# A change to a kernel

A Trainium2 kernel in raw Bass. Each change is traced through the code before it is run; then its result is given, and at the end why.

## The inputs

The reference program's inputs, by name, type and shape:

~~~text
x: float32 [4, 512, 256]
ctx_1024: float32 [4, 512, 256]
g_xattn: float32 [2]
g_ffn: float32 [2]
L0_ffn_gate_w: float32 [32, 256]
L0_ffn_expert_gate: float32 [32, 128, 256]
L0_ffn_expert_up: float32 [32, 128, 256]
L0_ffn_expert_down: float32 [32, 256, 128]
L0_ffn_shared_gate_w: float32 [128, 256]
L0_ffn_shared_up_w: float32 [128, 256]
L0_ffn_shared_down_w: float32 [256, 128]
L1_xattn_w_sim: float32 [768]
L1_xattn_b_sim: float32 [1]
L1_xattn_W_qv: float32 [1024, 256]
L1_xattn_b_qv: float32 [256]
L1_ffn_gate_w: float32 [8, 256]
L1_ffn_gate_bias: float32 [8]
L1_ffn_w1: float32 [8, 256, 256]
L1_ffn_w3: float32 [8, 256, 256]
L1_ffn_w2: float32 [8, 256, 256]
L1_ffn_sw1: float32 [512, 256]
L1_ffn_sw3: float32 [512, 256]
L1_ffn_sw2: float32 [256, 512]
~~~

## The kernel

This version passes the check below. Parts that the changes do not touch are left out, as marked.

~~~python
from contextlib import ExitStack
import concourse.bass as bass
from concourse import mybir
P = 128
BATCH, SEQ, DIM = 4, 512, 256
TOKENS = BATCH * SEQ
TILES = TOKENS // P
TPB = SEQ // P
CH = DIM // P
HEADS, HD = 16, 16
PAIRS = HEADS // 2
BAND = 64
WIN = P + 2 * BAND
# ... lines 14 to 20 left out
FF = 128
WCOLS = 2 * CH * FF + DIM
# ... lines 23 to 40 left out
def gated_xattn_moe_kernel(nc, x_in, kt_in, v_in, ctx_in, ctxt_in, consts_in, gates_in, rw0_in, w0_in,
                           wsim_in, w1row_in, bsim_in, wqv_in, bqv_in, rw1_in, rbias1_in, w1_in, out):
    ctx = ExitStack()
    with ctx:
        def sb(name, shape, dt, scope=ctx):
            return scope.enter_context(nc.sbuf_tensor(name, shape, dt))
        def sem(name):
            return ctx.enter_context(nc.semaphore(name))
        bank = [ctx.enter_context(nc.psum_tensor(f"bank{i}", [P, 512], F32)) for i in range(8)]
        x = sb("x", [P, TILES, DIM], F32)
        consts = sb("consts", [P, P + 2 + TPB * WIN], F32)
        ident = consts[:, 0:P]
        head_mask = consts[:, P:P + 2]
        band_f32 = consts[:, P + 2:P + 2 + TPB * WIN]
        gates = sb("gates", [P, 4], F32)
        tg = sb("tg", [P, 4], F32)
        stats = sb("stats", [P, TILES, 6], F32)
        meanvar = sb("meanvar", [P, TILES, 2], F32)
        varp = sb("varp", [P, TILES], F32)
        minus_half = sb("minus_half", [P, TPB], F32)
        rstd = sb("rstd", [P, TILES], F32)
        a0 = ExitStack()
        kst = sb("kst", [P, PAIRS, KCOLS], F32R, a0)
        kraw = sb("kraw", [P, 2, 896], F32, a0)
        khl0 = sb("khl0", [P, 2, 2, P + WIN], F32R, a0)
        khl1 = sb("khl1", [P, 2, 2, 896], F32R, a0)
        v3 = sb("v3", [P, VTILES, HEADS, VW], BF16, a0)
        vraw = sb("vraw", [P, 2, 5, DIM], F32, a0)
        band = sb("band", [P, TILES, WIN], BF16, a0)
        identb = sb("identb", [P, P], BF16, a0)
        qf = sb("qf", [P, 2, DIM], F32, a0)
        qn = sb("qn", [P, 2, PAIRS, 4, 32], F32R, a0)
        qst = sb("qst", [P, PAIRS, P], F32R, a0)
        qm = sb("qm", [P, 2, 2, PAIRS, P], F32R, a0)
        nmax = sb("nmax", [P, 4, 2], F32, a0)
        prob = sb("prob", [P, 4, 2, WIN], F32, a0)
        pth = sb("pth", [P, 4, 2, WIN], F16, a0)
        ptl = sb("ptl", [P, 4, 2, WIN], F16, a0)
        rden = sb("rden", [P, 2, PAIRS], F32, a0)
        rdeng = sb("rdeng", [P, 2, PAIRS], F32, a0)
        osum = sb("osum", [P, 2, PAIRS, HD], F32, a0)
        a0.close()
        xn = sb("xn", [P, TILES, DIM], F32)
        rt = ExitStack()
        xh = sb("xh", [P, CH, TOKENS], F32R, rt)
        xl = sb("xl", [P, CH, TOKENS], F32R, rt)
        wraw = sb("wraw", [P, 2, WCOLS], F32, rt)
        wh = sb("wh", [P, 2, WCOLS], F32R, rt)
        wl = sb("wl", [P, 2, WCOLS], F32R, rt)
        sil = sb("sil", [P, 2, 512], F32, rt)
        hid = sb("hid", [P, 2, 512], F32, rt)
        hidh = sb("hidh", [P, 2, 512], F32R, rt)
        hidl = sb("hidl", [P, 2, 512], F32R, rt)
        cw = sb("cw", [P, TILES, NB0], F32, rt)
        rraw = sb("rraw", [P, CH, E0], F32, rt)
        rwhl = sb("rwhl", [P, CH, 2 * E0], F32R, rt)
        rbias = sb("rbias", [P, E1], F32, rt)
        lgl = sb("lgl", [P, TILES, E0], F32, rt)
        lg = sb("lg", [P, TILES, E0], F32, rt)
        sc = sb("sc", [P, TILES, E0], F32, rt)
        msc = sb("msc", [P, TILES, E0], F32, rt)
        rep = sb("rep", [P, TILES, E0], F32, rt)
        selw = sb("selw", [P, TILES, E0], F32, rt)
        gs = sb("gs", [P, TILES, 8], F32, rt)
        rank = sb("rank", [P, TILES, 8], F32, rt)
        cmp = sb("cmp", [P, TILES, 8], F32, rt)
        top8 = sb("top8", [P, TILES, 8], F32, rt)
        rsum = sb("rsum", [P, TILES], F32, rt)
        rrec = sb("rrec", [P, TILES], F32, rt)
        rmx = sb("rmx", [P, TILES], F32, rt)
        rt.close()
        a1 = ExitStack()
        craw = sb("craw", [P, CH, SEQ], F32, a1)
        ctxh = sb("ctxh", [P, CH, SEQ], F32R, a1)
        ctxl = sb("ctxl", [P, CH, SEQ], F32R, a1)
        traw = sb("traw", [P, TPB, DIM], F32, a1)
        tokh = sb("tokh", [P, TPB, DIM], F32R, a1)
        tokl = sb("tokl", [P, TPB, DIM], F32R, a1)
        enc = sb("enc", [P, 3, CH, SEQ], F32, a1)
        ench = sb("ench", [P, 3, CH, SEQ], F32R, a1)
        encl = sb("encl", [P, 3, CH, SEQ], F32R, a1)
# ... lines 122 to 128 stand in the diff
        hql = sb("hql", [P, CH, SEQ], F32R, a1)
        prod = sb("prod", [P, CH, SEQ], F32, a1)
        prodh = sb("prodh", [P, CH, SEQ], F32R, a1)
        prodl = sb("prodl", [P, CH, SEQ], F32R, a1)
        wqv = sb("wqv", [P, 4 * CH, DIM], F32, a1)
        wqh = sb("wqh", [P, 3 * CH, DIM], F32R, a1)
        wql = sb("wql", [P, 3 * CH, DIM], F32R, a1)
        w14 = sb("w14", [P, CH, DIM], F32, a1)
        wsim = sb("wsim", [P, 2, CH], F32, a1)
        w1row = sb("w1row", [P, DIM], F32, a1)
        bqv = sb("bqv", [P, DIM], F32, a1)
        bqvg = sb("bqvg", [P, DIM], F32, a1)
        bsim = sb("bsim", [P, 1], F32, a1)
        junk = sb("junk", [P, DIM], F32, a1)
        rterm = sb("rterm", [P, TPB], F32, a1)
        nm1 = sb("nm1", [P, TPB], F32, a1)
        den1 = sb("den1", [P, TPB], F32, a1)
        rd1 = sb("rd1", [P, TPB], F32, a1)
        msim = sb("msim", [P, TPB], F32, a1)
        mx1 = sb("mx1", [P, 1], F32, a1)
        gmx1 = sb("gmx1", [P, 1], F32, a1)
        ngmx1 = sb("ngmx1", [P, 1], F32, a1)
        eb = sb("eb", [P, TPB], F32, a1)
        ebs = sb("ebs", [P, 1], F32, a1)
        ebt = sb("ebt", [P, 1], F32, a1)
        ebr = sb("ebr", [P, 1], F32, a1)
        batt = sb("batt", [P, TPB], F32, a1)
        hbar = sb("hbar", [P, CH], F32, a1)
        a1.close()
        s_const = sem("const_loaded")
        s_bandf = sem("band_loaded")
        s_gates = sem("gates_loaded")
        s_x = [sem(f"x_loaded{b}") for b in range(BATCH)]
        s_kraw = sem("kraw_loaded")
        s_vraw = [sem(f"vraw_loaded{i}") for i in range(2)]
        s_tg = sem("tanh_ready")
        s_band = sem("band_ready")
        s_identb = sem("identb_ready")
        s_ln = [sem(f"ln_stats{i}") for i in range(4)]
        s_lnp = [sem(f"ln_rsqrt{i}") for i in range(4)]
        s_fill = sem("pool_filled")
        s_khi = sem("k_hi")
        s_klo = sem("k_lo")
        s_kst0 = [sem(f"k_stacked0_{g}_") for g in range(4)]
        s_kst = [None] + [sem(f"k_stacked{i}") for i in (1, 2)]
        s_va = sem("v_parts_act")
        s_vd = sem("v_parts_dve")
        s_qn = sem("q_hi")
        s_ql = sem("q_lo")
        s_tq = sem("q_transposed")
        s_qst = sem("q_stacked")
        s_qm = sem("q_masked")
        s_s = sem("scores_ready")
        s_nm = sem("max_ready")
        s_p = sem("probs_ready")
        s_pt = sem("probs_transposed")
        s_pth = sem("pt_hi")
        s_ptl = sem("pt_lo")
        s_pv = sem("pv_done")
        s_rr = sem("rden_ready")
        s_o = sem("o_summed")
        s_os = sem("o_scaled")
        s_xa = sem("x_attended")
        class Moe:
            def __init__(self, n):
                def s(name):
                    return sem(f"{name}{n}")
                self.rload = s("router_loaded")
                self.rhi = s("router_hi")
                self.rlo = s("router_lo")
                self.xn = s("xn_ready")
                self.tr = s("xn_transposed")
                self.xh = s("xh_ready")
                self.xl = s("xl_ready")
# ... lines 203 to 219 left out
        s_a1 = {n: sem("a1_" + n) for n in (
            "par", "bq", "wq", "wqs", "wq2", "ctx_t", "ctx", "chi", "clo", "thi", "tlo", "xn", "tr", "enc", "ehi", "elo",
            "a", "ahi", "alo", "r", "sim", "nm", "p", "rd", "pn", "pt", "pth", "ptl", "msim", "mx", "gmx", "ngmx", "eb", "ebt",
# ... lines 223 to 229 left out
        def s_bank(k, par):
            return bank[TURN_BANKS[(10 * par + S_TURN[k]) % 4]]
        def q_bank(h, par):
            return bank[TURN_BANKS[(10 * par + Q_TURN[h]) % 4]]
# ... lines 234 to 241 left out
        def q_transpose(pe, t, h, par, to):
            pe.wait_ge(s_ql, t + 1)
            for j in range(4):
                src = f32(qn[:, par, 4 * h + j].rearrange("p a b -> p (a b)"))
                mm = pe.transpose(to[:, j * P:(j + 1) * P], src, ident)
            mm.then_inc(s_tq, 1)
        def attention_tensor(pe):
            pe.wait_ge(s_const, 16)
            for h in range(2):
                q_transpose(pe, 0, h, 0, bank[TURN_BANKS[2 + h]])
            def step(t, k, par, last):
                u = 8 * t + k
                if not last:
# ... lines 255 to 268 left out
                    for hh in range(2):
                        ks = kst[:, k, 128 * t:128 * t + WIN] if isinstance(t, int) else kst[:, k, bass.ds(128 * t, WIN)]
                        mm = pe.matmul(sp[:, hh * WIN:(hh + 1) * WIN], qm[:, par, hh, k, :], ks,
                                       start=False, stop=True, skip_group_check=True)
                    mm.then_inc(s_s, 1)
# ... lines 274 to 276 left out
                if late(u, 3) and not (isinstance(u, int) and u - 3 >= UNITS):
# ... lines 278 to 280 left out
                    for hh in range(2):
                        for kb in range(2):
                            mm = pe.transpose(bank[2 + (k + 1) % 2][:, hh * WIN + kb * P:hh * WIN + kb * P + P],
                                              prob[:, (k + 1) % 4, hh, kb * P:(kb + 1) * P], ident)
                    mm.then_inc(s_pt, 1)
                if late(u, 5):
# ... lines 287 to 295 left out
                    for hh in range(2):
                        head = 2 * kk + hh
                        o = bank[6 + kk // 4][:, (head % 8) * VW:(head % 8 + 1) * VW]
                        n = 0
                        for kb in range(2):
# ... lines 301 to 304 left out
                            for part in (pth, ptl):
                                mm = pe.matmul(o, part[:, (k + 3) % 4, hh, kb * P:(kb + 1) * P], vv,
                                               start=(n == 0), stop=(n == 3))
                                n += 1
                    mm.then_inc(s_pv, 1)
# ... lines 310 to 360 left out
        def attention_scalar(act):
            k_hi(0)
            act.wait_ge(s_gates, 16)
            nc.scalar.activation(tg[:, :], gates[:, :], ACT.Tanh).then_inc(s_tg, 1)
            v_act(0, 0)
            q_stack(act, 0, 0, bank[TURN_BANKS[2]])
            q_stack(act, 0, 1, bank[TURN_BANKS[3]])
            k_hi(1)
            def step(t, k, par, last):
                u = 8 * t + k
                if late(u, 3) and not (isinstance(u, int) and u - 3 >= UNITS):
# ... lines 372 to 374 left out
                    nc.scalar.activation(pth[:, (k + 1) % 4], bank[2 + (k + 1) % 2][:, :].rearrange("p (a b) -> p a b", a=2),
# ... lines 376 to 381 left out
                for hh in range(2):
                    e = nc.scalar.activation(prob[:, k % 4, hh, :], s_bank(k, par)[:, hh * WIN:(hh + 1) * WIN], ACT.Exp,
                                             bias=nmax[:, k % 4, hh:hh + 1])
# ... lines 385 to 405 left out
        def attention_vector(dve):
# ... lines 407 to 420 left out
            def o_sum(t, h):
# ... lines 422 to 425 left out
                ov = bank[6 + h][:, 0:8 * VW].rearrange("p (a b) -> p a b", a=8)
# ... lines 427 to 430 left out
                nc.vector.tensor_scalar(rdeng[:, h, :], rden[:, h, :], tg[:, 0:1], None, ALU.mult).then_inc(s_o, 1)
# ... lines 432 to 441 left out
            def step(t, k, par, last):
# ... lines 443 to 457 left out
                if late(u, 4) and not (isinstance(u, int) and u - 4 >= UNITS):
                    dve.wait_ge(s_pth, u - 3)
                    nc.vector.tensor_tensor(ptl[:, k % 4], bank[2 + k % 2][:, :].rearrange("p (a b) -> p a b", a=2),
# ... lines 461 to 558 left out
        def ln_norm(dve, n, b, ready):
            dve.wait_ge(s_lnp[n], 2 * b + 2)
            for t in range(TPB * b, TPB * b + TPB):
                op = nc.vector.tensor_scalar(xn[:, t, :], x[:, t, :], meanvar[:, t, 0:1], rstd[:, t:t + 1],
                                             ALU.subtract, ALU.mult)
            op.then_inc(ready, 1)
        def moe_prep_tensor(pe, L, m):
            ne = (E0, E1)[L]
            def transposes(b):
                pe.wait_ge(m.xn, b + 1)
                if b >= 2:
                    pe.wait_ge(m.xl, 2 * (b - 1))
                for c in range(CH):
                    for j in range(TPB):
                        mm = pe.transpose(bank[2 * (b % 2) + c][:, j * P:(j + 1) * P],
                                          xn[:, TPB * b + j, c * P:(c + 1) * P], ident)
                    mm.then_inc(m.tr, 1)
            def logits(b):
                pe.wait_ge(m.xl, 2 * (b + 1))
                for t in range(TPB * b, TPB * b + TPB):
                    lo = bank[4 + t // 8][:, (t % 8) * 2 * ne:(t % 8 + 1) * 2 * ne]
                    n = 0
                    for c in range(CH):
                        for part in (xh, xl):
                            mm = pe.matmul(lo, part[:, c, t * P:(t + 1) * P], rwhl[:, c, 0:2 * ne],
                                           start=(n == 0), stop=(n == 3))
                            n += 1
                mm.then_inc(m.lg, 1)
# ... lines 587 to 592 left out
        def moe_tensor(pe, L, m, nb):
            def gate_up(v, b, par):
# ... lines 595 to 600 left out
                for half, ready in ((0, m.gate), (1, m.up)):
                    if half == 1 and late(v, 2):
                        pe.wait_ge(m.h, v - 1)
                    o = bank[2 * half + vp]
                    n = 0
                    for c in range(CH):
                        w = slice((CH * half + c) * FF, (CH * half + c + 1) * FF)
                        for wp, xp in ((wh, xh), (wh, xl), (wl, xh)):
                            mm = pe.matmul(o[:, :], wp[:, par, w], xp[:, c, b * SEQ:(b + 1) * SEQ],
                                           start=(n == 0), stop=(n == 5))
                            n += 1
                    mm.then_inc(ready, 1)
            def down(v, b, par):
# ... lines 614 to 619 left out
                for j in range(TPB):
                    o = bank[4 + 2 * vp + j // 2][:, (j % 2) * DIM:(j % 2 + 1) * DIM]
                    n = 0
                    for hp, wp in ((hidh, wh), (hidh, wl), (hidl, wh)):
                        mm = pe.matmul(o, hp[:, vp, j * P:(j + 1) * P], wp[:, par, 2 * CH * FF:WCOLS],
                                       start=(n == 0), stop=(n == 2))
                        n += 1
                mm.then_inc(m.y, 1)
# ... lines 628 to 642 left out
        def moe_scalar(act, L, m, nb):
# ... lines 644 to 648 left out
            def step(v, b):
# ... lines 650 to 653 left out
                nc.scalar.activation(sil[:, vp], bank[vp][:, :], ACT.Silu).then_inc(m.sil, 1)
# ... lines 655 to 672 left out
        def moe_vector(dve, L, m, nb, routing):
            def add(v, e, b):
# ... lines 675 to 678 left out
                for j in range(TPB):
                    t = TPB * b + j
                    w = cw[:, t, e:e + 1] if isinstance(e, int) else cw[:, t, bass.ds(e, 1)]
                    op = nc.vector.scalar_tensor_tensor(
                        out=x[:, t, :], in0=bank[4 + 2 * vp + j // 2][:, (j % 2) * DIM:(j % 2 + 1) * DIM],
                        scalar=w, in1=x[:, t, :], op0=ALU.mult, op1=ALU.add)
                op.then_inc(m.acc, 1)
            def step(v, e, b):
# ... lines 687 to 691 left out
                nc.vector.tensor_tensor(hid[:, vp], sil[:, vp], bank[2 + vp][:, :], ALU.mult).then_inc(m.h, 1)
# ... lines 693 to 732 left out
        def moe_prep_vector(dve, L, m):
            n = 1 + 2 * L
            ne = (E0, E1)[L]
            if L == 0:
                ln_norm(dve, n, 0, m.xn)
# ... lines 738 to 741 left out
            for b in range(BATCH):
                if b + 1 < BATCH and (L == 0 or b + 1 == BATCH - 1):
                    ln_norm(dve, n, b + 1, m.xn)
                for c in range(CH):
                    dve.wait_ge(m.xh, 2 * b + c + 1)
                    cols = slice(b * SEQ, (b + 1) * SEQ)
                    nc.vector.tensor_tensor(xl[:, c, cols], bank[2 * (b % 2) + c][:, :], f32(xh[:, c, cols]),
                                            ALU.subtract).then_inc(m.xl, 1)
        def moe_prep_scalar(act, L, m):
# ... lines 751 to 753 left out
            for b in range(BATCH):
                for c in range(CH):
                    act.wait_ge(m.tr, 2 * b + c + 1)
                    nc.scalar.activation(xh[:, c, b * SEQ:(b + 1) * SEQ], bank[2 * (b % 2) + c][:, :],
                                         ACT.Copy).then_inc(m.xh, 1)
            act.wait_ge(m.lg, BATCH)
            for h in range(2):
                lv = bank[4 + h][:, 0:8 * 2 * ne].rearrange("p (t e) -> p t e", t=8)
# ... lines 762 to 780 left out
        def logits_sum(dve, link, m, ne):
            dve.wait_ge(m.lgl, 1)
            for h in range(2):
                lv = bank[4 + h][:, 0:8 * 2 * ne].rearrange("p (t e) -> p t e", t=8)
# ... lines 785 to 790 left out
        def route0_vector(dve, m):
# ... lines 792 to 795 left out
            link(nc.vector.tensor_scalar(cw[:, :, 0:SH0], cw[:, :, 0:SH0], tg[:, 2:3], None, ALU.mult))
# ... lines 797 to 804 left out
                                             ALU.mult))
                for t in range(TILES):
                    op = nc.vector.max(top8[:, t, :], msc[:, t, :])
                link(op)
            def chosen():
                for t in range(TILES):
                    op = nc.vector.match_replace(out=rep[:, t, :], in_to_replace=top8[:, t, :], in_values=msc[:, t, :],
                                                 imm_value=-1.0)
                link(op)
                link(nc.vector.tensor_tensor(selw[:, :, :], rep[:, :, :], msc[:, :, :], ALU.not_equal))
            def weights():
                link(nc.vector.tensor_tensor(selw[:, :, :], selw[:, :, :], msc[:, :, :], ALU.mult))
                link(nc.vector.tensor_reduce(rsum[:, :], selw[:, :, :], AX_X, ALU.add))
                link(nc.vector.tensor_scalar(rsum[:, :], rsum[:, :], 1e-12, None, ALU.max))
                link(nc.vector.reciprocal(rrec[:, :], rsum[:, :]))
                link(nc.vector.tensor_scalar(rrec[:, :], rrec[:, :], tg[:, 2:3], None, ALU.mult))
                link(nc.vector.tensor_tensor(cw[:, :, SH0:NB0], selw[:, :, :], over_experts(rrec[:, :], E0), ALU.mult))
            return groups, candidates, chosen, weights
        def route0_scalar(act, m):
            act.wait_ge(m.lgl, 2)
            nc.scalar.activation(sc[:, :, :], lg[:, :, :], ACT.Sigmoid).then_inc(m.ra, 1)
        def route1_vector(dve, m):
            link = Chain(dve, m.rs)
            logits_sum(dve, link, m, E1)
            link(nc.vector.tensor_reduce(rmx[:, :], lg[:, :, 0:E1], AX_X, ALU.max))
            link(nc.vector.tensor_tensor(msc[:, :, 0:E1], lg[:, :, 0:E1], over_experts(rmx[:, :], E1), ALU.subtract))
            link(nc.vector.memset(cw[:, :, 0:SH1], 1.0))
            link(nc.vector.tensor_scalar(cw[:, :, 0:SH1], cw[:, :, 0:SH1], tg[:, 3:4], None, ALU.mult))
            def softmax():
                dve.wait_ge(m.ra, 1)
                link(nc.vector.tensor_reduce(rsum[:, :], rep[:, :, 0:E1], AX_X, ALU.add))
                link(nc.vector.reciprocal(rrec[:, :], rsum[:, :]))
                link(nc.vector.tensor_tensor(sc[:, :, 0:E1], rep[:, :, 0:E1], over_experts(rrec[:, :], E1), ALU.mult))
                link(nc.vector.tensor_tensor(gs[:, :, :], sc[:, :, 0:E1],
                                             rbias[:, :].unsqueeze(1).broadcast_to([P, TILES, E1]), ALU.add))
            def order():
                ranks(link, gs)
            def weights():
                link(nc.vector.tensor_scalar(cmp[:, :, :], rank[:, :, :], float(TOP1) - 0.5, None, ALU.is_lt))
                link(nc.vector.tensor_tensor(selw[:, :, 0:E1], cmp[:, :, :], sc[:, :, 0:E1], ALU.mult))
                link(nc.vector.tensor_scalar(selw[:, :, 0:E1], selw[:, :, 0:E1], tg[:, 3:4], None, ALU.mult))
            def spread():
                link(nc.vector.tensor_copy(cw[:, :, SH1:NB1].rearrange("p t (e k) -> p t e k", k=2),
                                           selw[:, :, 0:E1].unsqueeze(3).broadcast_to([P, TILES, E1, 2])))
            return softmax, order, weights, spread
        def route1_scalar(act, m):
            act.wait_ge(m.rs, 2)
            nc.scalar.activation(rep[:, :, 0:E1], msc[:, :, 0:E1], ACT.Exp).then_inc(m.ra, 1)
        A = s_a1
        def sync_a1(sp):
            sp.wait_ge(moe[0].acc, 4 * NB0)
            for b in range(BATCH):
                if b:
                    sp.wait_ge(A["clo"], b)
                sp.dma_start(craw[:, :, :], ctxt_in[:, :, b * SEQ:(b + 1) * SEQ]).then_inc(A["ctx_t"], 16)
                if b:
                    sp.wait_ge(A["tlo"], b)
                sp.dma_start(traw[:, :, :], ctx_in[:, b * TPB:(b + 1) * TPB, :]).then_inc(A["ctx"], 16)
                if b == 0:
                    sp.dma_start(wsim[:, :, :], wsim_in).then_inc(A["par"], 16)
                    sp.dma_start(w1row[:, :], w1row_in.broadcast_to([P, DIM])).then_inc(A["par"], 16)
                    sp.dma_start(bsim[:, :], bsim_in.broadcast_to([P, 1])).then_inc(A["par"], 16)
                    sp.dma_start(bqv[:, :], bqv_in.broadcast_to([P, DIM])).then_inc(A["par"], 16)
                    sp.dma_start(wqv[:, :, :], wqv_in).then_inc(A["wq"], 16)
        def tensor_a1(pe):
            def transposes(b):
                pe.wait_ge(A["xn"], b + 1)
                if b >= 1:
                    pe.wait_ge(A["a"], 2 * b)
                if b >= 2:
                    pe.wait_ge(A["hbc"], b - 1)
                for c in range(CH):
                    for j in range(TPB):
# ... lines 878 to 887 stand in the diff
                    for c in range(CH):
                        for ap_, cp in ((aench, ctxh), (aench, ctxl), (aencl, ctxh)):
                            mm = pe.matmul(bank[j % 2][:, :], ap_[:, c, j * P:(j + 1) * P], cp[:, c, :],
                                           start=(k == 0), stop=(k == 5))
                            k += 1
                    mm.then_inc(A["sim"], 1)
            def probs_transposed(b, chunks):
                pe.wait_ge(A["pn"], 4 * b + 4)
                for jc in chunks:
                    if jc >= 2:
                        pe.wait_ge(A["ptl"], 4 * b + jc - 1)
# ... lines 899 to 905 stand in the diff
                pe.wait_ge(A["batt"], b + 1)
                if b + 1 < BATCH:
                    pe.wait_ge(A["a"], 2 * b + 4)
                for c in range(CH):
                    for j in range(TPB):
                        mm = pe.matmul(bank[2][:, c:c + 1], xn[:, TPB * b + j, c * P:(c + 1) * P], batt[:, j:j + 1],
                                       start=(j == 0), stop=(j == TPB - 1))
                mm.then_inc(A["hb"], 1)
            def attended(b):
                pe.wait_ge(A["tlo"], b + 1)
                if b:
                    pe.wait_ge(A["prod"], 2 * b)
                for c in range(CH):
                    k = 0
                    for jc in range(TPB):
                        if c == 0:
                            pe.wait_ge(A["ptl"], 4 * b + jc + 1)
                        for tp, pp in ((tokh, p1th), (tokh, p1tl), (tokl, p1th)):
                            mm = pe.matmul(bank[6 + c][:, :], tp[:, jc, c * P:(c + 1) * P], pp[:, jc, :],
                                           start=(k == 0), stop=(k == 11))
                            k += 1
                    mm.then_inc(A["hq"], 1)
            def output(b):
                pe.wait_ge(A["elo"], b + 1)
                pe.wait_ge(A["wlo"], b + 1)
                for j0 in (0, 2):
                    for g, (fh, fl) in enumerate(((ench[:, b % 3], encl[:, b % 3]), (hqh, hql), (prodh, prodl))):
# ... lines 933 to 958 stand in the diff
                output(b)
        def scalar_a1(act):
            def encoder(b):
                if b >= 3:
                    act.wait_ge(A["o"], 4 * (b - 2))
                    act.wait_ge(A["prod"], 2 * (b - 2))
                for c in range(CH):
                    act.wait_ge(A["tr"], 2 * b + c + 1)
                    nc.scalar.activation(ench[:, b % 3, c, :], bank[2 + c][:, :], ACT.Copy).then_inc(A["ehi"], 1)
                    nc.scalar.activation(enc[:, b % 3, c, :], bank[2 + c][:, :], ACT.Copy).then_inc(A["enc"], 1)
                if b:
                    act.wait_ge(A["sim"], 4 * b)
                for c in range(CH):
                    act.wait_ge(A["a"], 2 * b + c + 1)
                    nc.scalar.activation(aench[:, c, :], aenc[:, c, :], ACT.Copy).then_inc(A["ahi"], 1)
            def context(b):
                act.wait_ge(A["ctx_t"], 16 * b + 16)
                if b:
                    act.wait_ge(A["sim"], 4 * b)
                nc.scalar.activation(ctxh[:, :, :], craw[:, :, :], ACT.Copy).then_inc(A["chi"], 1)
            def tokens(b):
                act.wait_ge(A["ctx"], 16 * b + 16)
# ... lines 981 to 992 stand in the diff
                nc.scalar.activation(eb[:, :], msim[:, :], ACT.Exp, bias=ngmx1[:, :],
                                     accum_out=ebs[:, :]).then_inc(A["eb"], 1)
            def probs_high(b, chunks):
                if b and 0 in chunks:
                    act.wait_ge(A["hq"], 2 * b)
                for jc in chunks:
                    act.wait_ge(A["pt"], 4 * b + jc + 1)
                    nc.scalar.activation(p1th[:, jc, :], bank[4 + jc % 2][:, :], ACT.Copy).then_inc(A["pth"], 1)
            def weights_high(b):
                act.wait_ge(A["w14"], b + 1)
                if b:
                    act.wait_ge(A["o"], 4 * b)
                nc.scalar.activation(wqh[:, 0:CH, :], w14[:, :, :], ACT.Copy).then_inc(A["whi"], 1)
            def attended_high(b):
                for c in range(CH):
                    act.wait_ge(A["hq"], 2 * b + c + 1)
                    nc.scalar.activation(hqh[:, c, :], bank[6 + c][:, :], ACT.Copy).then_inc(A["hqh"], 1)
            def product_high(b):
                for c in range(CH):
                    act.wait_ge(A["prod"], 2 * b + c + 1)
                    nc.scalar.activation(prodh[:, c, :], prod[:, c, :], ACT.Copy).then_inc(A["prh"], 1)
            context(0)
            encoder(0)
# ... lines 1016 to 1031 stand in the diff
                if b + 1 < BATCH:
                    row_exp(b + 1)
                product_high(b)
                if b + 1 < BATCH:
                    tokens(b + 1)
                if b + 2 < BATCH:
                    encoder(b + 2)
        def vector_a1(dve):
            def row_terms(b):
                if b:
                    dve.wait_ge(A["msim"], b)
                for j in range(TPB):
                    if 4 * b + j:
                        dve.wait_ge(A["r"], 4 * b + j)
                    nc.vector.tensor_tensor_reduce(out=junk[:, :], in0=xn[:, TPB * b + j, :], in1=w1row[:, :], scale=1.0,
                                                   scalar=bsim[:, 0:1], op0=ALU.mult, op1=ALU.add,
                                                   accum_out=rterm[:, j:j + 1]).then_inc(A["r"], 1)
            def encoder(b):
                if b:
                    dve.wait_ge(A["alo"], b)
                for c in range(CH):
                    dve.wait_ge(A["enc"], 2 * b + c + 1)
                    nc.vector.tensor_scalar(aenc[:, c, :], bank[2 + c][:, :], wsim[:, 1, c:c + 1], wsim[:, 0, c:c + 1],
                                            ALU.mult, ALU.add).then_inc(A["a"], 1)
# ... lines 1056 to 1066 stand in the diff
                    dve.wait_ge(A["eb"], b)
                nc.vector.tensor_tensor(msim[:, :], rterm[:, :], nm1[:, :], ALU.subtract).then_inc(A["msim"], 1)
                dve.wait_ge(A["msim"], b + 1)
                nc.vector.tensor_reduce(mx1[:, :], msim[:, :], AX_X, ALU.max).then_inc(A["mx"], 1)
            def normalised(b):
                for j in range(TPB):
# ... lines 1073 to 1079 stand in the diff
            def row_softmax(b):
                dve.wait_ge(A["ebt"], b + 1)
                nc.vector.reciprocal(ebr[:, :], ebt[:, :]).then_inc(A["ebr"], 1)
                dve.wait_ge(A["ebr"], b + 1)
                nc.vector.tensor_scalar(batt[:, :], eb[:, :], ebr[:, 0:1], None, ALU.mult).then_inc(A["batt"], 1)
            def probs_low(b, chunks):
                for jc in chunks:
                    dve.wait_ge(A["pth"], 4 * b + jc + 1)
                    nc.vector.tensor_tensor(p1tl[:, jc, :], bank[4 + jc % 2][:, :], f32(p1th[:, jc, :]),
                                            ALU.subtract).then_inc(A["ptl"], 1)
            def weights_by_bar(b):
                dve.wait_ge(A["hb"], b + 1)
                nc.vector.tensor_copy(hbar[:, :], bank[2][:, 0:CH]).then_inc(A["hbc"], 1)
                dve.wait_ge(A["hbc"], b + 1)
                for c in range(CH):
                    op = nc.vector.scalar_tensor_tensor(out=w14[:, c, :], in0=wqv[:, 3 * CH + c, :], scalar=hbar[:, c:c + 1],
                                                        in1=wqv[:, c, :], op0=ALU.mult, op1=ALU.add)
                op.then_inc(A["w14"], 1)
            def weights_low(b):
                dve.wait_ge(A["whi"], b + 1)
                nc.vector.tensor_tensor(wql[:, 0:CH, :], w14[:, :, :], f32(wqh[:, 0:CH, :]),
                                        ALU.subtract).then_inc(A["wlo"], 1)
            def features(b):
                for c in range(CH):
                    dve.wait_ge(A["hqh"], 2 * b + c + 1)
                    nc.vector.tensor_tensor(prod[:, c, :], enc[:, b % 3, c, :], bank[6 + c][:, :],
                                            ALU.mult).then_inc(A["prod"], 1)
                    nc.vector.tensor_tensor(hql[:, c, :], bank[6 + c][:, :], f32(hqh[:, c, :]),
                                            ALU.subtract).then_inc(A["hql"], 1)
                for c in range(CH):
                    dve.wait_ge(A["prh"], 2 * b + c + 1)
                    nc.vector.tensor_tensor(prodl[:, c, :], prod[:, c, :], f32(prodh[:, c, :]),
                                            ALU.subtract).then_inc(A["prl"], 1)
            def residual(b):
                dve.wait_ge(A["xb"], TPB * (b + 1))
# ... lines 1115 to 1121 stand in the diff
            ln_norm(dve, 2, 0, A["xn"])
            dve.wait_ge(A["par"], 64)
            nc.vector.tensor_scalar(bqvg[:, :], bqv[:, :], tg[:, 1:2], None, ALU.mult).then_inc(A["bq"], 1)
            encoder(0)
            dve.wait_ge(A["xn"], 1)
# ... lines 1127 to 1133 stand in the diff
            nc.vector.tensor_tensor(wql[:, CH:3 * CH, :], wqv[:, CH:3 * CH, :], f32(wqh[:, CH:3 * CH, :]),
                                    ALU.subtract).then_inc(A["wq2"], 1)
            row_softmax(0)
            ln_norm(dve, 2, 2, A["xn"])
# ... lines 1138 to 1148 stand in the diff
                features(b)
                if b + 1 < BATCH:
                    row_softmax(b + 1)
                if b + 3 < BATCH:
# ... lines 1153 to 1166 stand in the diff
                nc.gpsimd.tensor_tensor(ctxl[:, :, :], craw[:, :, :], f32(ctxh[:, :, :]), ALU.subtract).then_inc(A["clo"], 1)
            def encoder_low(b):
                pool.wait_ge(A["enc"], 2 * b + 2)
                nc.gpsimd.tensor_tensor(encl[:, b % 3], enc[:, b % 3], f32(ench[:, b % 3]),
                                        ALU.subtract).then_inc(A["elo"], 1)
            def token_low(b):
                pool.wait_ge(A["thi"], b + 1)
                nc.gpsimd.tensor_tensor(tokl[:, :, :], traw[:, :, :], f32(tokh[:, :, :]), ALU.subtract).then_inc(A["tlo"], 1)
            def add_bias(b):
                pool.wait_ge(A["xn"], b + 1)
                for t in range(TPB * b, TPB * b + TPB):
                    nc.gpsimd.tensor_tensor(x[:, t, :], x[:, t, :], bqvg[:, :], ALU.add).then_inc(A["xb"], 1)
            def row_max(b):
                pool.wait_ge(A["mx"], b + 1)
                nc.gpsimd.partition_all_reduce(gmx1[:, :], mx1[:, :], P, RMAX).then_inc(A["gmx"], 1)
            def row_sum(b):
                pool.wait_ge(A["eb"], b + 1)
                nc.gpsimd.partition_all_reduce(ebt[:, :], ebs[:, :], P, RADD).then_inc(A["ebt"], 1)
            ln_rsqrt(pool, 2, 0)
            ln_rsqrt(pool, 2, 1)
            context_low(0)
            encoder_low(0)
            pool.wait_ge(A["bq"], 1)
            add_bias(0)
            ln_rsqrt(pool, 2, 2)
            row_max(0)
            token_low(0)
            row_sum(0)
            context_low(1)
            encoder_low(1)
            add_bias(1)
            for b in range(BATCH):
                if b + 1 < BATCH:
                    row_max(b + 1)
                if b + 3 < BATCH:
                    ln_rsqrt(pool, 2, b + 3)
                if b + 2 < BATCH:
                    context_low(b + 2)
                if b + 1 < BATCH:
                    row_sum(b + 1)
                if b + 2 < BATCH:
                    add_bias(b + 2)
                if b + 1 < BATCH:
                    token_low(b + 1)
                if b + 2 < BATCH:
                    encoder_low(b + 2)
        @block.sync
        def _(sp):
            def load_keys(s):
                if s >= 1:
                    sp.wait_ge(s_klo, s)
                a, b = KPIECES[s]
                sp.dma_start(kraw[:, :, 0:b - a], kt_in[:, :, a:b]).then_inc(s_kraw, 16)
            def load_values(g):
                if g >= 2:
                    sp.wait_ge(s_vd, 2 * g - 2)
                a, b = VGROUPS[g]
                sp.dma_start(vraw[:, g % 2, 0:b - a, :], v_in[:, a:b, :]).then_inc(s_vraw[g % 2], 16)
            def load_x(b):
                sp.dma_start(x[:, b * TPB:(b + 1) * TPB, :], x_in[:, b * TPB:(b + 1) * TPB, :]).then_inc(s_x[b], 16)
            def stack_keys(s):
                sp.wait_ge(s_klo, s + 1)
                a, b = KPIECES[s]
                parts = khl1 if s else khl0
                for g in range(4):
                    for r, part in enumerate((0, 1, 1, 0)):
                        sp.dma_start(kst[32 * r:32 * r + 32, 2 * g:2 * g + 2, a:b].bitcast(F32),
                                     parts[32 * g:32 * g + 32, part].bitcast(F32)).then_inc(s_kst[s] or s_kst0[g], 16)
            load_x(0)
            load_keys(0)
            sp.dma_start(consts[:, 0:P + 2], consts_in[:, 0:P + 2]).then_inc(s_const, 16)
            sp.dma_start(band_f32, consts_in[:, P + 2:]).then_inc(s_bandf, 16)
            load_values(0)
            sp.dma_start(gates[:, :], gates_in.broadcast_to([P, 4])).then_inc(s_gates, 16)
# ... lines 1241 to 1312 left out
def kernel(**inputs):
# ... lines 1314 to 1319 left out
    def by_tile(v):
        return v.reshape(-1, P, DIM).transpose(1, 0, 2)
    def by_chunk(w):
        return w.reshape(-1, P, w.shape[1]).transpose(1, 0, 2)
    tokens = a["ctx_1024"].reshape(TOKENS, DIM)
# ... lines 1325 to 1337 left out
    arrays = {
        "x": by_tile(a["x"]), "kt": kt, "v": by_tile(padded), "ctx": by_tile(tokens), "ctxt": by_chunk(tokens.T),
        "consts": consts, "gates": np.concatenate([a["g_xattn"], a["g_ffn"]])[None],
        "rw0": by_chunk(a["L0_ffn_gate_w"].T), "w0": w0, "wsim": wsim, "w1row": a["L1_xattn_w_sim"][None, 0:DIM],
# ... lines 1342 to 1347 left out
    args.append(nc.dram_tensor("out", (P, TILES, DIM), mb.dt.float32, kind="ExternalOutput").ap())
    gated_xattn_moe_kernel(nc, *args)
    r = run(nc, [arrays], core_ids=[0])
    return np.asarray(r.results[0]["out"]).transpose(1, 0, 2).reshape(BATCH, SEQ, DIM)
~~~

## The check

Each version is built for the chip and then run in the instruction-level simulator with its race detector on. The run must end, and the outputs must be finite and agree with the reference within bounds. A version can fail by a data race, a semaphore race, a deadlock, NaN or inf, wrong values, a read of memory that it has not written, or a refusal by the build. The simulator fills memory that was never written with NaN and refuses most reads of bytes that still belong to an earlier tile.

## Change 1, to the kernel above

~~~diff
--- before.py
+++ after.py
@@ -122,7 +122,7 @@
         aenc = sb("aenc", [P, CH, SEQ], F32, a1)
         aench = sb("aench", [P, CH, SEQ], F32R, a1)
         aencl = sb("aencl", [P, CH, SEQ], F32R, a1)
-        prob1 = sb("prob1", [P, TPB, SEQ], F32, a1)
+        prob1 = sb("prob1", [P, 2, TPB, SEQ], F32, a1)
         p1th = sb("p1th", [P, TPB, SEQ], F32R, a1)
         p1tl = sb("p1tl", [P, TPB, SEQ], F32R, a1)
         hqh = sb("hqh", [P, CH, SEQ], F32R, a1)
@@ -878,10 +878,10 @@
                         mm = pe.transpose(bank[2 + c][:, j * P:(j + 1) * P], xn[:, TPB * b + j, c * P:(c + 1) * P],
                                           ident)
                     mm.then_inc(A["tr"], 1)
-            def scores(b):
+            def scores(b, tiles):
                 pe.wait_ge(A["alo"], b + 1)
                 pe.wait_ge(A["clo"], b + 1)
-                for j in range(TPB):
+                for j in tiles:
                     if 4 * b + j >= 2:
                         pe.wait_ge(A["p"], 4 * b + j - 1)
                     k = 0
@@ -899,7 +899,7 @@
                     elif b:
                         pe.wait_ge(A["x"], 4 * b)
                     for j in range(TPB):
-                        mm = pe.transpose(bank[4 + jc % 2][:, j * P:(j + 1) * P], prob1[:, j, jc * P:(jc + 1) * P],
+                        mm = pe.transpose(bank[4 + jc % 2][:, j * P:(j + 1) * P], prob1[:, b % 2, j, jc * P:(jc + 1) * P],
                                           ident)
                     mm.then_inc(A["pt"], 1)
             def context_bar(b):
@@ -933,26 +933,26 @@
                         if g and j0 == 0:
                             pe.wait_ge(A["hql" if g == 1 else "prl"], 2 * b + 2)
                         for j in (j0, j0 + 1):
-                            if g == 0 and j0:
-                                pe.wait_ge(A["x"], 4 * b + j - 1)
                             k = 0
                             for c in range(CH):
                                 for fp, wp in ((fh, wqh), (fh, wql), (fl, wqh)):
-                                    mm = pe.matmul(bank[4 + j % 2][:, 0:DIM], fp[:, c, j * P:(j + 1) * P],
+                                    mm = pe.matmul(bank[4 + j % 2][:, (j // 2) * DIM:(j // 2 + 1) * DIM], fp[:, c, j * P:(j + 1) * P],
                                                    wp[:, CH * g + c, :], start=(g == 0 and k == 0),
                                                    stop=(g == 2 and k == 5))
                                     k += 1
                             if g == 2:
                                 mm.then_inc(A["o"], 1)
             transposes(0)
-            scores(0)
+            scores(0, range(TPB))
             transposes(1)
             for b in range(BATCH):
                 probs_transposed(b, (0, 1))
+                if b + 1 < BATCH:
+                    scores(b + 1, (0, 1))
                 context_bar(b)
                 probs_transposed(b, (2, 3))
                 if b + 1 < BATCH:
-                    scores(b + 1)
+                    scores(b + 1, (2, 3))
                 if b + 2 < BATCH:
                     transposes(b + 2)
                 attended(b)
@@ -981,12 +981,12 @@
                 if b:
                     act.wait_ge(A["hq"], 2 * b)
                 nc.scalar.activation(tokh[:, :, :], traw[:, :, :], ACT.Copy).then_inc(A["thi"], 1)
-            def softmax(b):
-                if b:
-                    act.wait_ge(A["pt"], 4 * b)
-                for j in range(TPB):
+            def softmax(b, tiles):
+                if b >= 2 and 0 in tiles:
+                    act.wait_ge(A["pt"], 4 * (b - 1))
+                for j in tiles:
                     act.wait_ge(A["nm"], 4 * b + j + 1)
-                    nc.scalar.activation(prob1[:, j, :], bank[j % 2][:, :], ACT.Exp, bias=nm1[:, j:j + 1],
+                    nc.scalar.activation(prob1[:, b % 2, j, :], bank[j % 2][:, :], ACT.Exp, bias=nm1[:, j:j + 1],
                                          accum_out=den1[:, j:j + 1]).then_inc(A["p"], 1)
             def row_exp(b):
                 act.wait_ge(A["ngmx"], b + 1)
@@ -1016,16 +1016,18 @@
             tokens(0)
             act.wait_ge(A["wq"], 16)
             nc.scalar.activation(wqh[:, CH:3 * CH, :], wqv[:, CH:3 * CH, :], ACT.Copy).then_inc(A["wqs"], 1)
-            softmax(0)
+            softmax(0, range(TPB))
             context(1)
             row_exp(0)
             encoder(1)
             for b in range(BATCH):
                 probs_high(b, (0, 1))
+                if b + 1 < BATCH:
+                    softmax(b + 1, (0, 1))
                 weights_high(b)
                 probs_high(b, (2, 3))
                 if b + 1 < BATCH:
-                    softmax(b + 1)
+                    softmax(b + 1, (2, 3))
                 if b + 2 < BATCH:
                     context(b + 2)
                 attended_high(b)
@@ -1056,11 +1058,12 @@
                 dve.wait_ge(A["ahi"], 2 * b + 2)
                 nc.vector.tensor_tensor(aencl[:, :, :], aenc[:, :, :], f32(aench[:, :, :]),
                                         ALU.subtract).then_inc(A["alo"], 1)
-            def maxima(b):
-                for j in range(TPB):
+            def maxima(b, tiles):
+                for j in tiles:
                     dve.wait_ge(A["sim"], 4 * b + j + 1)
                     nc.vector.tensor_reduce(nm1[:, j:j + 1], bank[j % 2][:, :], AX_X, ALU.max,
                                             negate=True).then_inc(A["nm"], 1)
+            def row_maxima(b):
                 dve.wait_ge(A["nm"], 4 * b + 4)
                 dve.wait_ge(A["r"], 4 * b + 4)
                 if b:
@@ -1073,7 +1076,7 @@
                     dve.wait_ge(A["p"], 4 * b + j + 1)
                     nc.vector.reciprocal(rd1[:, j:j + 1], den1[:, j:j + 1]).then_inc(A["rd"], 1)
                     dve.wait_ge(A["rd"], 4 * b + j + 1)
-                    nc.vector.tensor_scalar(prob1[:, j, :], prob1[:, j, :], rd1[:, j:j + 1], None,
+                    nc.vector.tensor_scalar(prob1[:, b % 2, j, :], prob1[:, b % 2, j, :], rd1[:, j:j + 1], None,
                                             ALU.mult).then_inc(A["pn"], 1)
                 dve.wait_ge(A["gmx"], b + 1)
                 nc.vector.tensor_scalar(ngmx1[:, :], gmx1[:, :], -1.0, None, ALU.mult).then_inc(A["ngmx"], 1)
@@ -1115,7 +1118,7 @@
                 for j in range(TPB):
                     t = TPB * b + j
                     dve.wait_ge(A["o"], t + 1)
-                    nc.vector.scalar_tensor_tensor(out=x[:, t, :], in0=bank[4 + j % 2][:, 0:DIM], scalar=tg[:, 1:2],
+                    nc.vector.scalar_tensor_tensor(out=x[:, t, :], in0=bank[4 + j % 2][:, (j // 2) * DIM:(j // 2 + 1) * DIM], scalar=tg[:, 1:2],
                                                    in1=x[:, t, :], op0=ALU.mult, op1=ALU.add).then_inc(A["x"], 1)
             ln_stats(dve, 2, 0)
             ln_stats(dve, 2, 1)
@@ -1127,7 +1130,8 @@
             row_terms(0)
             ln_norm(dve, 2, 1, A["xn"])
             ln_stats(dve, 2, 2)
-            maxima(0)
+            maxima(0, range(TPB))
+            row_maxima(0)
             normalised(0)
             encoder(1)
             dve.wait_ge(A["wqs"], 1)
@@ -1138,11 +1142,14 @@
             row_terms(1)
             for b in range(BATCH):
                 probs_low(b, (0, 1))
+                if b + 1 < BATCH:
+                    maxima(b + 1, (0, 1))
                 weights_by_bar(b)
                 probs_low(b, (2, 3))
                 weights_low(b)
                 if b + 1 < BATCH:
-                    maxima(b + 1)
+                    maxima(b + 1, (2, 3))
+                    row_maxima(b + 1)
                     normalised(b + 1)
                 if b + 3 < BATCH:
                     ln_stats(dve, 2, b + 3)
@@ -1153,14 +1160,15 @@
                     ln_norm(dve, 2, b + 3, A["xn"])
                 if b + 2 < BATCH:
                     encoder(b + 2)
-                    dve.wait_ge(A["xn"], b + 3)
-                    row_terms(b + 2)
                 if b == BATCH - 1:
                     for other in range(b):
                         ln_stats(dve, 3, other)
                     for other in range(b):
                         ln_norm(dve, 3, other, moe[1].xn)
                 residual(b)
+                if b + 2 < BATCH:
+                    dve.wait_ge(A["xn"], b + 3)
+                    row_terms(b + 2)
         def pool_a1(pool):
             def context_low(b):
                 pool.wait_ge(A["chi"], b + 1)
~~~

### Trace

1. The diff, hunk by hunk.
- `prob1` becomes `[P, 2, TPB, SEQ]`, 8 KiB more per partition in scope `a1`.
- PE `scores(b, tiles)`: loops over a subset; banks 0/1, semaphores `p`, `sim`.
- PE `probs_transposed` reads `prob1[:, b % 2, ...]`; banks 4/5.
- PE `output`: the wait on `A["x"]` for `j0 == 2` is removed; tile j writes `bank[4 + j % 2]`, columns `(j // 2) * DIM` onward.
- PE order: `scores(b + 1, (0, 1))` before `context_bar(b)`, `(2, 3)` in the old place.
- ACT `softmax(b, tiles)`: writes slot `b % 2`; the `pt` wait becomes `4 * (b - 1)` for `b >= 2`.
- ACT order: `softmax(b + 1, (0, 1))` before `weights_high(b)`.
- DVE `maxima` splits into `maxima(b, tiles)` and `row_maxima(b)`; `nm1`, `msim`.
- DVE `normalised` uses slot `b % 2`.
- DVE `residual` reads columns `(j // 2) * DIM` of banks 4/5.
- DVE prologue calls both halves.
- DVE order: `maxima(b + 1, (0, 1))` before `weights_by_bar(b)`.
- DVE `row_terms(b + 2)` and its `xn` wait move after `residual(b)`.

2. Space. The printed `a1` tensors in KiB per partition: `craw`, `ctxh`, `ctxl`, `traw`, `tokh`, `tokl` 24; `enc`, `ench`, `encl` 36; three `aenc*` 12; `prob1` 16; `p1th`, `p1tl` 16; `hqh`, `hql`, three `prod*` 20; `wqv` 8, `wqh` 6, `wql` 6, `w14` 2; four rows of 1 KiB 4. Sum 150. Persistent: `x` 16, `xn` 16, `consts` about 4.5 (1154 floats), small statistics under 1. Total about 188 KiB, some 20 KiB below the roughly 208 KiB usable. It fits.

3. `prob1` slots. Can `softmax(b)` overwrite a slot PE still transposes? Slot `b % 2` was last read by `probs_transposed(b - 2, ...)`, whose four chunks bring `pt` to `4 * (b - 2) + 4 = 4 * (b - 1)`. For b = 2 the wait is `pt >= 4`, for b = 3 `pt >= 8`; both match. DVE's in-place scaling of batch b − 2 precedes those transposes through `pe.wait_ge(A["pn"], 4 * b + 4)`. Each tile j of slots 0 and 1 is written by `softmax(0)` and `softmax(1)` before the wait `p >= 4 * b + j + 1` in `normalised` passes. Closed.

4. Banks 0/1 under the split. The order of tiles is still 4b+j ascending, so `sim`, `nm`, `p` count as before. `scores(1, (0, 1))` waits `p >= 3` and `p >= 4`, meaning tiles 2 and 3 have been exponentiated, and those waited on `nm`. The wait `pe.wait_ge(A["p"], 4 * b + j - 1)` holds the bank.

5. `den1`, `nm1`, `rd1` have one slot. `softmax(b + 1, (0, 1))` writes `den1[:, 0:2]` after `nm >= 4b + 5`, which follows `sim`, which PE issues after its wait `pn >= 4b + 4` in `probs_transposed(b, (0, 1))`; each `pn` follows the `rd` wait, so the reciprocals have finished. `maxima(b + 1, (0, 1))` overwrites `nm1[:, 0:2]`. ACT's read as bias is covered by `p` through PE. DVE's read in `row_maxima(b)` is followed by `dve.wait_ge(A["msim"], b + 1)`, which completes before anything later issues. Closed by that line.

6. Deadlock on trip 0. PE `scores(1, (0, 1))` needs `alo >= 2` (DVE `encoder(1)` in the prologue, fed by ACT `encoder(1)` and PE `transposes(1)`, all before the loops) and `clo >= 2` (Pool `context_low(1)`, after `row_sum(0)`, fed by ACT `context(1)` and `row_exp(0)`). All are reachable. DVE `maxima(1, (0, 1))` then runs, ACT `softmax(1, (0, 1))` runs, `context_bar(0)` needs `batt >= 1` from the prologue. Trip 1: `scores(2, (0, 1))` needs `alo >= 3` from DVE `encoder(2)` in trip 0, which needs `transposes(2)` of trip 0 and ACT `encoder(2)` at the end of its trip 0; none waits on trip-1 work. `clo >= 3` comes from Pool's trip 0 after `context(2)`, which waits `sim >= 8`, reached in PE trip 0. Trip 2 repeats this with `alo >= 4`; trip 3 skips the scores. No cycle.

7. Moved `row_terms(b + 2)`. It still waits `msim >= b + 2`, raised by `row_maxima(b + 1)` earlier in the trip, and precedes `row_maxima(b + 2)`, which waits `r >= 4b + 12`. It reads `xn`, which `residual` does not write. Values are unchanged.

8. `output(b)` without the `x` wait. In the passing code tile j = 2 waited `x >= 4b + 1` and j = 3 waited `x >= 4b + 2`: DVE had finished reading tiles 0 and 1. Now, for b = 0, `j0 = 0`, `g = 2`: six matmuls of j = 0 into bank 4 columns 0:256 end with `o = 1`; six of j = 1 into bank 5 end with `o = 2`. PE continues at once with `j0 = 2`, `g = 0`: j = 2 writes bank 4 columns 256:512. The wait `if g and j0 == 0` is false there, so PE waits for nothing during its 36 matmuls into banks 4 and 5.

9. DVE meanwhile. `residual(0)` runs `dve.wait_ge(A["o"], t + 1)` with t = 0 and reads `bank[4][:, 0:256]` on all 128 partitions once `o >= 1`; t = 1 reads `bank[5][:, 0:256]` once `o >= 2`. Is either read ordered against PE's writes for j = 2 and 3? After them it would need `o >= 3` or `o >= 4`; before them PE would need the `x` wait, now gone. The earlier waits on `xb`, `prh` do not involve those matmuls. So a DVE read and a PE write are unordered on the same bank and the same quadrants, at disjoint columns. The Trainium skill, page "PSUM — Partial Sum Buffer", states that a different address in the same bank and quadrant still collides, that a TensorE write against a VectorE read raises the collision error, and that guarding must go by bank and quadrant rather than by address. This is a bank conflict on each of the four batches. The timing invites it too: DVE's last work of `features(0)` gates `g == 2`, so DVE reaches `residual(0)` shortly after `encoder(2)`, near the time of the second half.

10. Written-bits in the shared bank. The `start=True` of j = 2 clears the bits of all of bank 4, but j = 0's group ended at `stop=(g == 2 and k == 5)` before it, and only bits are cleared, not data. Groups j = 0 and j = 1 interleave in different banks. The sums are right; no wrong values arise here. Columns 256:512 are overwritten by the start matmul before the read for t = 2.

11. Bank reuse afterwards. `probs_transposed(b + 1, (0, 1))` waits `x >= 4 * (b + 1)`, all four reads done. That line closes the next use.

12. Weighing. Space, slots, counts and ordering close in steps 2 to 7, 10 and 11. The one open fault is step 9: DVE's read of columns 0:256 of banks 4 and 5 is unordered against PE's writes to columns 256:512 of the same banks, first met in batch 0. The bytes are disjoint, so a pass remains possible only if the conflict were judged by address. The forecast is a data race by PSUM bank conflict.

Verdict before the run: it fails with a data race (chance of passing: 10 in 100).

### Result

The version failed with a data race.

~~~text
PsumBankConflict: PSUM bank conflict (core 0): DVE READ(bank4) and the earlier PE WRITE(bank4) both use PSUM bank 4, partitions 0-31, and nothing orders them: the earlier instruction is PE instruction #5498 and engine DVE is only synchronized with PE instructions through #5462.
Prior Instruction I-3390 :  PE Matmult out=[dt.float32@bank4_set+256:[[512, 128], [1, 256]]] in=[dt.float32r@wqh_set+1280:[[1536, 128], [1, 256]], dt.float32r@prodl_set+768:[[1024, 128], [1, 128]]] start_tensor_calc=False stop_tensor_calc=True tile_size=(128, 128) tile_position=(0, 0)  update:S[a1_o]++1
Current Instruction I-7509 : DVE TensorScalarPtr wait:S[a1_o]>=1 out=[dt.float32@x_set:[[4096, 128], [1, 256]]] in=[dt.float32@bank4_set:[[512, 128], [1, 256]], dt.float32@tg_set+1:[[4, 128], [1, 1]], dt.float32@x_set:[[4096, 128], [1, 256]]] op0=AluOpType.mult reverse0=False op1=AluOpType.add reverse1=False apply_transpose=False is_tensor_scalar_addr=False is_scalar_tensor_tensor=True is_tensor_tensor_scan=False negate_second_output=False  update:S[a1_x]++1
~~~

## Trying a fix

Step 9 found this: PE #5498, the j = 0 or 1 kind of `prodl` matmul at `bank4_set+256`, is tile 2, and DVE's `S[a1_o]>=1` read is tile 0. Repair needs order or separate banks; banks 6 and 7, already drained, keep PE free of the `x` wait.

~~~diff
--- before.py
+++ after.py
@@ -937,5 +937,5 @@
                             for c in range(CH):
                                 for fp, wp in ((fh, wqh), (fh, wql), (fl, wqh)):
-                                    mm = pe.matmul(bank[4 + j % 2][:, (j // 2) * DIM:(j // 2 + 1) * DIM], fp[:, c, j * P:(j + 1) * P],
+                                    mm = pe.matmul(bank[4 + j][:, 0:DIM], fp[:, c, j * P:(j + 1) * P],
                                                    wp[:, CH * g + c, :], start=(g == 0 and k == 0),
                                                    stop=(g == 2 and k == 5))
@@ -1119,5 +1119,5 @@
                     t = TPB * b + j
                     dve.wait_ge(A["o"], t + 1)
-                    nc.vector.scalar_tensor_tensor(out=x[:, t, :], in0=bank[4 + j % 2][:, (j // 2) * DIM:(j // 2 + 1) * DIM], scalar=tg[:, 1:2],
+                    nc.vector.scalar_tensor_tensor(out=x[:, t, :], in0=bank[4 + j][:, 0:DIM], scalar=tg[:, 1:2],
                                                    in1=x[:, t, :], op0=ALU.mult, op1=ALU.add).then_inc(A["x"], 1)
             ln_stats(dve, 2, 0)
~~~

Each tile gets its own bank, so no residual read shares one with a later output write. PE's `hql` and `prl` waits at `j0 == 0` cover all reads of banks 6 and 7 before tile 2. `attended(b + 1)` follows `x >= 4 * (b + 1)` in `probs_transposed`. No count or space changes. The remaining risk is the handover to the second expert layer, whose waits are partly left out, or a fault in the early scores. Chance of passing: 88 in 100.

The patched version passed the check.

The run confirms the bank split for the simulator; the patched version was not run on a chip. It cures the fault: the `x` wait stays dropped, only the column packing goes. By the code, restoring that wait would also do (not run). In the text before the patch, "the j = 0 or 1 kind" is false: offset 768 = 512 + 2·128 is j = 2. Banks do recur in the next batch's `output`, behind `x >= 4 * (b + 1)`. The forecast left the handover's left-out waits open.

## Why change 1 failed

The Trainium skill, page "PSUM — Partial Sum Buffer", gives the rule: two engines must be ordered per bank and quadrant, even at disjoint columns. Before the change, `pe.wait_ge(A["x"], 4 * b + j - 1)` kept PE out of a bank until DVE had read it.

By that page a chip raises a collision error, and the colliding read mostly gets wrong data, when the two accesses overlap in time (not run).

The trace in hindsight. Steps 8 and 9 decided it, and they hold. The result settles the doubt in step 12: the conflict is judged by bank and quadrant, not by address. The message names only bank 4 in batch 0; bank 5 and the later batches follow from the code (not run). The timing remark in step 9 was a guess; the verdict needs only the missing order. Step 6 rested partly on the left-out bodies of `ln_stats` and `ln_rsqrt`. The trace named no second fault, and the pass of the patched version shows none behind the first.

To carry over. When a change drops a PE wait because two matmul results now sit in different columns of one PSUM bank, check each VectorE or ScalarE read of that bank against every matmul into the bank on the same quadrants: each such matmul must be ordered either before the read or after it.
